# A change to a kernel

A Trainium2 kernel in raw Bass. Each change is traced through the code before it is run; then its result is given, and at the end why.

## The inputs

The reference program's inputs, by name, type and shape:

~~~text
x: float32 [16, 64, 512]
ctx_1024: float32 [16, 1601, 256]
L0_xattn_Wq: float32 [512, 512]
L0_xattn_bq: float32 [512]
L0_xattn_Wk: float32 [256, 512]
L0_xattn_bk: float32 [512]
L0_xattn_Wv: float32 [256, 512]
L0_xattn_bv: float32 [512]
L0_xattn_Wkv_dca: float32 [256, 1024]
L0_xattn_bkv_dca: float32 [1024]
L0_xattn_qn_w: float32 [32]
L0_xattn_qn_b: float32 [32]
L0_xattn_kn_w: float32 [32]
L0_xattn_kn_b: float32 [32]
L0_xattn_kn_dca_w: float32 [32]
L0_xattn_kn_dca_b: float32 [32]
L0_xattn_Wo: float32 [512, 512]
L0_xattn_bo: float32 [512]
L0_attn_q_project: float32 [2048, 512]
L0_attn_k_project: float32 [512, 512]
L0_attn_v_project: float32 [512, 512]
L0_attn_q_bias: float32 [2048]
L0_attn_k_bias: float32 [512]
L0_attn_v_bias: float32 [512]
L0_attn_o_project: float32 [512, 2048]
L0_attn_ln_weight: float32 [512]
L0_ffn_router_w: float32 [8, 512]
L0_ffn_w1: float32 [2048, 512]
L0_ffn_b1: float32 [2048]
L0_ffn_w2: float32 [512, 2048]
L0_ffn_b2: float32 [512]
~~~

## The kernel

This version passes the check below. Parts that the changes do not touch are left out, as marked.

~~~python
from contextlib import ExitStack
import numpy as np
import concourse.bass as bass
from concourse import mybir
F32 = mybir.dt.float32
I32 = mybir.dt.int32
F32R = mybir.dt.float32r
ALU = mybir.AluOpType
ACT = mybir.ActivationFunctionType
AX = mybir.AxisListType
P = 128
B, S, H = 16, 64, 512
# ... lines 13 to 36 left out
KTS = (KTILES + 1) // 2
# ... lines 38 to 54 left out
def stage_a(nc, qT, ident, a):
    with ExitStack() as ctx:
# ... lines 57 to 98 left out
        def _(dve):
            v = nc.vector
            link = chain(dve, s_ch)
            def normalise(hf):
                ts = range(hf * HT, (hf + 1) * HT)
                for t in ts:
                    if t % 2 == 0:
                        dve.wait_ge(s_x[t // 2], 16)
                    link(v.bn_stats(stats[:, t, :], x[:, t, :]))
                for t in ts:
                    link(v.bn_aggr(mv[:, t, :], stats[:, t, :]))
                of = slice(hf * HT, (hf + 1) * HT)
                link(v.tensor_scalar(v1[:, of], mv[:, of, 1], LN_EPS, None, ALU.add))
                rsqrt(link, v, v1[:, of], r1[:, of], t1[:, of])
                for t in ts:
                    v.tensor_scalar(xn[:, t, :], x[:, t, :], mv[:, t, 0:1], r1[:, t:t + 1],
                                    ALU.subtract, ALU.mult).then_inc(xn_ready, 1)
# ... lines 116 to 122 left out
                sqh = sq[:, :, :].rearrange("p t (h d) -> p (t h) d", d=XD)[:, of, :]
                link(v.tensor_reduce(qm[:, of], heads, AX.X, ALU.add))
                link(v.tensor_scalar(qm[:, of], qm[:, of], -1.0 / XD, None, ALU.mult))
                mean = qm[:, of].rearrange("p (n o) -> p n o", o=1).broadcast_to([P, HT * XH, XD])
                v.tensor_tensor(heads, heads, mean, ALU.add).then_inc(q_centred, 1)
                dve.wait_ge(q_squared, hf + 1)
                link(v.tensor_reduce(qv[:, of], sqh, AX.X, ALU.add))
                link(v.tensor_scalar(qv[:, of], qv[:, of], 1.0 / XD, QK_EPS, ALU.mult, ALU.add))
                rsqrt(link, v, qv[:, of], qr[:, of], qt[:, of])
                for t in range(hf * HT, (hf + 1) * HT):
                    ht = q[:, t, :].rearrange("p (h d) -> p h d", d=XD)
                    rt = qr[:, t * XH:(t + 1) * XH].rearrange("p (n o) -> p n o", o=1).broadcast_to([P, XH, XD])
                    v.tensor_tensor(ht, ht, rt, ALU.mult).then_inc(qn_ready, 1)
            normalise(0)
            normalise(1)
            dve.wait_ge(s_w, 80)
            queries(0)
            queries(1)
        @block.scalar
        def _(act):
            def transposed(t):
                act.wait_ge(xT_ready, t + 1)
                if t >= 2:
                    act.wait_ge(q_ready, t - 1)
                nc.scalar.activation(xnT[:, t % 2, :, :].rearrange("p c n -> p (c n)"), ps_t[t % 2][:, :],
                                     ACT.Copy).then_inc(xT_copied, 1)
            def squares(hf):
                act.wait_ge(q_centred, hf + 1)
                of = slice(hf * HT, (hf + 1) * HT)
                nc.scalar.activation(sq[:, of, :], q[:, of, :], ACT.Square).then_inc(q_squared, 1)
            for t in range(TILES):
                transposed(t)
            squares(0)
            act.wait_ge(s_w, 80)
            for t in range(TILES):
                if t == HT:
                    squares(1)
                act.wait_ge(qT_ready, t + 1)
                nc.scalar.activation(qT[:, :, t * P:(t + 1) * P],
                                     ps_t[t % 2][:, :].rearrange("p (g n) -> p g n", n=P), ACT.Identity,
                                     bias=qnb[:, 0:1], scale=qnw[:, 0:1]).then_inc(qT_copied, 1)
        @block.tensor
        def _(pe):
            pe.wait_ge(s_w, 80)
            def project(t):
                pe.wait_ge(xT_copied, t + 1)
                if t >= 4:
                    pe.wait_ge(q_copied, t - 3)
                for c in range(HC):
                    last = nc.tensor.matmul(ps_q[t % 4][:, :], xnT[:, t % 2, c, :], wq[:, c, :],
                                            start=c == 0, stop=c == HC - 1)
                last.then_inc(q_ready, 1)
            for t in range(TILES):
                pe.wait_ge(xn_ready, t + 1)
                if t >= 2:
                    pe.wait_ge(xT_copied, t - 1)
                for c in range(HC):
                    last = nc.tensor.transpose(ps_t[t % 2][:, c * P:(c + 1) * P], xn[:, t, c * P:(c + 1) * P],
                                               ident[:, :])
                last.then_inc(xT_ready, 1)
                if t:
                    project(t - 1)
            project(TILES - 1)
            for t in range(TILES):
                pe.wait_ge(qn_ready, t + 1)
                pe.wait_ge(xT_copied, TILES)
                if t >= 2:
                    pe.wait_ge(qT_copied, t - 1)
                for g in range(HC):
                    last = nc.tensor.transpose(ps_t[t % 2][:, g * P:(g + 1) * P], q[:, t, g * P:(g + 1) * P],
                                               ident[:, :])
                last.then_inc(qT_ready, 1)
def bank_uses(more):
    order = [("V", m) for m in range(KTS)]
    if more:
        order += [("K", m) for m in range(KTS)]
    order += [("P", s) for s in range(AHEAD)]
    for s in range(STEPS):
        if more:
            order += [("T", j) for j in range(KTS) if KEY_STEPS[j] == s]
# ... lines 203 to 209 stand in the diff
        def sb(name, shape, dt=F32):
            return ctx.enter_context(nc.sbuf_tensor(name, shape, dt))
        def sem(name):
            return ctx.enter_context(nc.semaphore(name))
        HW = 8 * XD
        yh, yl = sb("yh", [P, KDC, KCOLS], F32R), sb("yl", [P, KDC, KCOLS], F32R)
        yraw = sb("yraw", [P, 2, KDC, 4 * P])
        yd = sb("yd", [P, KDC, LAST])
        wh, wl = sb("wh", [P, KDC, 2, 2 * HW], F32R), sb("wl", [P, KDC, 2, 2 * HW], F32R)
        wd = sb("w_dca", [P, KDC, 2, 2 * HW])
        bkm = sb("bk_main", [P, 2, HW])
        bkd = sb("bk_dca", [P, 2, HW])
        cols = sb("cols", [P, 12])
        mean_w, mean_b = sb("mean_w", [P, 2 * KDC, 8]), sb("mean_b", [P, 2 * 8])
        Kc = sb("Kc", [P, KTILES, HW])
        Sq = sb("Sq", [P, KTILES, HW])
        Kf = sb("Kf", [P, 2, 2, 2 * P])
        kTh, kTl = sb("kTh", [P, 2, KCOLS], F32R), sb("kTl", [P, 2, KCOLS], F32R)
        Vh, Vl = sb("Vh", [P, KTILES, HW], F32R), sb("Vl", [P, KTILES, HW], F32R)
        qb = sb("qb", [P, 2, 2, P])
        qbh, qbl = sb("qbh", [P, 2, 2, P], F32R), sb("qbl", [P, 2, 2, P], F32R)
        Pr = sb("Pr", [P, PAIRS, KCOLS])
        PTh, PTl = sb("PTh", [P, AHEAD, 4 * P], F32R), sb("PTl", [P, AHEAD, 4 * P], F32R)
        nb = sb("nb", [P, PAIRS, 4])
        nbs = sb("nbs", [P, PAIRS, 2])
        sums = sb("sums", [P, PAIRS, 3])
        linv = sb("linv", [P, PAIRS, 2])
        NV = KTILES * 8
        var, rst, ntmp = sb("var", [P, NV]), sb("rst", [P, NV]), sb("ntmp", [P, NV])
        ps_s = ctx.enter_context(nc.psum_tensor("ps_s", [P, 4, 512], F32))
        ps_w = [ctx.enter_context(nc.psum_tensor(f"ps_w{i}", [P, 512], F32)) for i in range(3)]
        ps_v = ctx.enter_context(nc.psum_tensor("ps_v", [P, 512], F32))
        s_w = sem("b_w")
        s_y = [sem(f"b_y{c}") for c in range(4)]
        s_q = sem("b_q")
        dve_chain = sem("dve_chain")
        centred = sem("centred")
        w_ready, pads_zero, yh_ready, y_split = sem("w_ready"), sem("pads_zero"), sem("yh_ready"), sem("y_split")
        filled, read = [sem(f"filled{i}") for i in range(3)], [sem(f"read{i}") for i in range(3)]
        s_done, bias_ready, exp_done, linv_ready, p_scaled = (
            sem("s_done"), sem("bias_ready"), sem("exp_done"), sem("linv_ready"), sem("p_scaled"))
        vh_ready, kf_ready, kh_ready, kl_ready = sem("vh_ready"), sem("kf_ready"), sem("kh_ready"), sem("kl_ready")
        sq_done, sums_done, var_ready, kn_ready = sem("sq_done"), sem("sums_done"), sem("var_ready"), sem("kn_ready")
        ph_ready, pv_done, ctx_copied, qb_ready = sem("ph_ready"), sem("pv_done"), sem("ctx_copied"), sem("qb_ready")
        Y0 = tuple(range(0, KTILES, 4))
        block = ctx.enter_context(nc.Block())
        def units(body, fori):
            with fori(0, B - 1) as i:
                body(i * 2, 0, True)
                body(i * 2, 1, True)
            body(2 * (B - 1), 0, True)
            body(2 * (B - 1), 1, False)
        FULL, ENDING = bank_uses(True), bank_uses(False)
        IN_SLOT = [len(range(i, len(FULL), 3)) for i in range(3)]
        IN_PROLOGUE = [len(range(i, len(PROLOGUE), 3)) for i in range(3)]
        def use(U, kind, j, more=True):
            if U is None:
                n = PROLOGUE.index((kind, j))
                return n % 3, n // 3
            n = (FULL if more else ENDING).index((kind, j))
            bank = n % 3
            return bank, U * IN_SLOT[bank] + (IN_PROLOGUE[bank] + n // 3)
        def tiles_of(m):
            return range(2 * m, min(2 * m + 2, KTILES))
        def rows_of(t):
            return P if t < KT_FULL else LAST
        @block.sync
        def _(sp):
            wraw = Pr[:, 0:2, :].rearrange("p a n -> p (a n)")[:, 0:4 * 2 * HW]
            sp.dma_start(wraw, a["wm"].rearrange("p c f n -> p (c f n)")).then_inc(s_w, 16)
            for dst, name in ((wd, "wd"), (bkm, "bkm"), (bkd, "bkd"), (cols, "cols")):
                sp.dma_start(dst[tuple([slice(None)] * len(dst.shape))], a[name]).then_inc(s_w, 16)
            def load(c, yb):
                if c < 3:
                    sp.dma_start(yraw[:, c % 2, :, :], yb[:, :, c * 4 * P:(c + 1) * 4 * P]).then_inc(s_y[c], 16)
                else:
                    sp.dma_start(yd[:, :, :], yb[:, :, KT_FULL * P:KCOLS]).then_inc(s_y[c], 16)
            def queries(par, at):
                for i in range(4):
                    r, c = slice(32 * i, 32 * i + 32), slice(64 * (i % 2), 64 * (i % 2) + 64)
# ... lines 290 to 320 left out
        def _(pe):
# ... lines 322 to 348 left out
            def key_transposes(b, n, W, j):
                pe.wait_ge(kn_ready, W * KTS + (j + 1))
# ... lines 351 to 363 left out
            def slot(u0, par, more):
# ... lines 365 to 427 left out
                for s in range(STEPS):
                    weigh(s)
                    for j in range(KTS):
                        if more and KEY_STEPS[j] == s:
# ... lines 432 to 436 left out
        def _(dve):
# ... lines 438 to 476 left out
            def square_sums(W, t0, t1):
                dve.wait_ge(sq_done, W * 2 + (1 if t1 <= CHUNKS[0][1] else 2))
# ... lines 479 to 482 left out
            def root_start(c):
                x, y, t = var[:, columns(c)], rst[:, columns(c)], ntmp[:, columns(c)]
                link(v.tensor_scalar(x, x, 1.0 / XD, QK_EPS, ALU.mult, ALU.add))
                link(v.tensor_scalar(t.bitcast(I32), x.bitcast(I32), 1, None, ALU.logical_shift_right))
                link(v.tensor_scalar(y.bitcast(I32), t.bitcast(I32), -1.0, 1597463007.0, ALU.mult, ALU.add))
            def root_step(c, last):
                x, y, t = var[:, columns(c)], rst[:, columns(c)], ntmp[:, columns(c)]
                link(v.tensor_tensor(t, y, y, ALU.mult))
                link(v.scalar_tensor_tensor(t, t, -0.5, x, ALU.mult, ALU.mult))
                step = v.scalar_tensor_tensor(y, t, 1.5, y, ALU.add, ALU.mult)
                if last:
                    step.then_inc(var_ready, 1)
                else:
                    link(step)
            def keys_high(W, j):
                dve.wait_ge(kf_ready, W * KTS + (j + 1))
                n = 2 * P if j < KTS - 1 else LAST
                v.tensor_copy(kTh[:, :, j * 256:j * 256 + n], Kf[:, j % 2, :, 0:n]).then_inc(kh_ready, 1)
            def queries(W):
                dve.wait_ge(s_q, W * 64 + 64)
# ... lines 503 to 509 left out
            for c in range(2):
                root_start(c)
                for i in range(3):
                    root_step(c, i == 2)
# ... lines 514 to 517 left out
            def slot(u0, par, more):
# ... lines 519 to 522 left out
                def values_low(m):
                    b, n = use(U, "V", m, more)
                    dve.wait_ge(vh_ready, U * KTS + (m + 1))
                    if m < KTS - 1:
                        v.tensor_tensor(Vl[:, 2 * m:2 * m + 2, :], ps_w[b][:, :].rearrange("p (t n) -> p t n", n=HW),
                                        Vh[:, 2 * m:2 * m + 2, :].bitcast(F32), ALU.subtract).then_inc(read[b], 1)
                    else:
                        for r, c0 in ((slice(0, 64), 0), (slice(64, LAST), HW)):
                            last = v.tensor_tensor(Vl[r, KT_FULL, :], ps_w[b][r, c0:c0 + HW],
                                                   Vh[r, KT_FULL, :].bitcast(F32), ALU.subtract)
                        last.then_inc(read[b], 1)
                def maxima(p):
                    done = lambda part: U * 3 * PAIRS + (3 * p + part)
                    dve.wait_ge(s_done, done(1))
                    v.tensor_reduce(nb[:, p, 0:1], ps_s[:, 0:2, 0:SCH], AX.XY, ALU.max, negate=True)
                    dve.wait_ge(s_done, done(2))
                    link(v.tensor_reduce(nb[:, p, 1:2], ps_s[:, 2, 0:SCH], AX.X, ALU.max, negate=True))
                    v.tensor_tensor(nb[:, p, 0:1], nb[:, p, 0:1], nb[:, p, 1:2], ALU.min)
                    dve.wait_ge(s_done, done(3))
                    v.tensor_reduce(nb[:, p, 2:3], ps_s[:, 3, 0:MAIN3], AX.X, ALU.max, negate=True)
                    link(v.tensor_reduce(nb[:, p, 3:4], ps_s[:, 3, DCA_AT - 3 * SCH:SCH], AX.X, ALU.max,
                                         negate=True))
                    v.tensor_scalar(nbs[:, p, 0:1], nb[:, p, 0:1], nb[:, p, 2:3], XSCALE, ALU.min, ALU.mult)
                    v.tensor_scalar(nbs[:, p, 1:2], nb[:, p, 3:4], XSCALE, None,
                                    ALU.mult).then_inc(bias_ready, 1)
                def inverse(p):
                    dve.wait_ge(exp_done, U * 8 + (2 * p + 4))
                    link(v.tensor_tensor(sums[:, p, 0:1], sums[:, p, 0:1], sums[:, p, 2:3], ALU.add))
                    v.reciprocal(linv[:, p, :], sums[:, p, 0:2]).then_inc(linv_ready, 1)
                def keys(m):
                    if more:
                        key_bias(*use(U, "K", m), 1 - par, m)
                def low(s):
                    b, _ = use(U, "P", s, more)
                    dve.wait_ge(ph_ready, U * STEPS + (s + 1))
                    n, c1 = (P, 512) if s % KTS < KTS - 1 else (LAST, 256)
                    v.tensor_tensor(PTl[0:n, s % AHEAD, 0:c1], ps_w[b][0:n, 0:c1],
                                    PTh[0:n, s % AHEAD, 0:c1].bitcast(F32), ALU.subtract).then_inc(read[b], 1)
                def context(g):
                    dve.wait_ge(pv_done, U * 2 + (g + 1))
                    gg = 2 * par + g
                    for i in range(4):
                        r = slice(32 * i, 32 * i + 32)
                        last = v.tensor_scalar(up[r, gg, bass.ds(u0 * 32, S)], ps_v[r, 64 * i:64 * i + 64],
                                               cols[r, 4 + gg:5 + gg], cols[r, 8 + gg:9 + gg], ALU.add, ALU.add)
                    last.then_inc(ctx_copied, 1)
                for m in range(0, 3):
                    values_low(m)
                maxima(0)
                for m in range(3, KTS):
                    values_low(m)
                inverse(0)
                maxima(1)
                for m in range(0, 3):
                    keys(m)
                inverse(1)
                maxima(2)
                keys(3)
                keys(4)
                keys(5)
                inverse(2)
                maxima(3)
                keys(6)
                low(0)
                if more:
                    square_sums(U + 1, 0, 4)
                low(1)
                if more:
                    square_sums(U + 1, 4, 8)
                low(2)
                if more:
                    root_start(0)
                inverse(3)
                low(3)
                if more:
                    root_step(0, False)
                if more:
                    root_step(0, False)
                low(4)
                if more:
                    root_step(0, True)
                low(5)
                low(6)
# ... lines 606 to 620 stand in the diff
                    while more and high < KTS and KEY_STEPS[high] + AHEAD <= s + 0:
                        keys_high(U + 1, high)
# ... lines 623 to 628 stand in the diff
                        keys_high(U + 1, j)
                context(1)
                if more:
                    assert made[0] == (par + 1) * LINKS, made
            LINKS = 3 * PAIRS + 3 + 2 * (3 + 8) + 1
            units(slot, dve.Fori)
        @block.scalar
        def _(act):
            s_ = nc.scalar
            def y_high(c, batch):
                act.wait_ge(s_y[c], batch * 16 + 16)
                src = yraw[:, c % 2, :, :] if c < 3 else yd[:, :, :]
                s_.activation(yh[:, :, Y0[c] * P:min((Y0[c] + 4) * P, KCOLS)], src, ACT.Copy).then_inc(yh_ready, 1)
            def squares(W, c, b, n):
                t0, t1 = CHUNKS[c]
                act.wait_ge(read[b], n + 1)
                s_.activation(Sq[:, t0:t1, :], Kc[:, t0:t1, :], ACT.Square).then_inc(sq_done, 1)
            def keys_out(b, n, W, j):
                act.wait_ge(filled[b], n + 1)
                if not (isinstance(W, int) and W == 0 and j < 2):
                    act.wait_ge(kl_ready, W * KTS + (j - 1))
                src = ps_w[b][:, :].rearrange("p (g n) -> p g n", g=2)
                if j < KTS - 1:
                    s_.activation(Kf[:, j % 2, :, :], src, ACT.Identity, scale=cols[:, 0:1],
                                  bias=cols[:, 1:2]).then_inc(kf_ready, 1)
                else:
                    s_.activation(Kf[:, j % 2, :, 0:64], src[:, :, 0:64], ACT.Identity, scale=cols[:, 0:1],
                                  bias=cols[:, 1:2])
                    s_.activation(Kf[:, j % 2, :, 64:LAST], src[:, :, 64:LAST], ACT.Identity, scale=cols[:, 2:3],
                                  bias=cols[:, 3:4]).then_inc(kf_ready, 1)
                act.wait_ge(kf_ready, W * KTS + (j + 1))
                act.sem_inc(read[b], 1)
            for c in range(4):
                y_high(c, 0)
            act.wait_ge(w_ready, 1)
            squares(0, 0, *use(None, "K", 3))
            squares(0, 1, *use(None, "K", KTS - 1))
            for j in range(KTS):
                keys_out(*use(None, "T", j), 0, j)
            s_.activation(sums[:, 0, :], nb[:, 0, 0:3], ACT.Copy).then_inc(exp_done, 2)
            def slot(u0, par, more):
                U = u0 + par
                def values(m):
                    b, n = use(U, "V", m, more)
                    act.wait_ge(filled[b], n + 1)
                    if m < KTS - 1:
                        s_.activation(Vh[:, 2 * m:2 * m + 2, :], ps_w[b][:, :].rearrange("p (t n) -> p t n", n=HW),
                                      ACT.Copy).then_inc(vh_ready, 1)
                    else:
                        s_.activation(Vh[0:64, KT_FULL, :], ps_w[b][0:64, 0:HW], ACT.Copy)
                        s_.activation(Vh[64:LAST, KT_FULL, :], ps_w[b][64:LAST, HW:2 * HW],
                                      ACT.Copy).then_inc(vh_ready, 1)
                def next_y(c):
                    if par == 1 and more:
                        y_high(c, u0 // 2 + 1)
                def exps(p):
                    act.wait_ge(bias_ready, U * PAIRS + (p + 1))
                    s_.activation(Pr[:, p, 0:3 * SCH].rearrange("p (c n) -> p c n", n=SCH), ps_s[:, 0:3, 0:SCH],
                                  ACT.Exp, bias=nbs[:, p, 0:1], scale=XSCALE, accum_out=sums[:, p, 0:1]).then_inc(exp_done, 1)
                    s_.activation(Pr[:, p, 3 * SCH:MAIN], ps_s[:, 3, 0:MAIN3], ACT.Exp, bias=nbs[:, p, 0:1],
                                  scale=XSCALE, accum_out=sums[:, p, 2:3])
                    s_.activation(Pr[:, p, DCA_AT:KCOLS], ps_s[:, 3, DCA_AT - 3 * SCH:SCH], ACT.Exp,
                                  bias=nbs[:, p, 1:2], scale=XSCALE, accum_out=sums[:, p, 1:2]).then_inc(exp_done, 1)
                def high(s):
                    b, n = use(U, "P", s, more)
                    act.wait_ge(filled[b], n + 1)
                    r, c1 = (P, 512) if s % KTS < KTS - 1 else (LAST, 256)
                    s_.activation(PTh[0:r, s % AHEAD, 0:c1], ps_w[b][0:r, 0:c1], ACT.Copy).then_inc(ph_ready, 1)
                values(0)
                values(1)
                next_y(0)
                values(2)
                values(3)
                exps(0)
                next_y(1)
                values(4)
                values(5)
                values(6)
                next_y(2)
                exps(1)
                next_y(3)
                exps(2)
                if more:
                    squares(U + 1, 0, *use(U, "K", 3))
                high(0)
                high(1)
                exps(3)
                if more:
                    squares(U + 1, 1, *use(U, "K", KTS - 1))
                high(2)
                high(3)
                out = 0
                for s in range(4, STEPS + 3):
                    while more and out < KTS and KEY_STEPS[out] + AHEAD <= s:
                        keys_out(*use(U, "T", out), U + 1, out)
                        out += 1
                    if s < STEPS:
                        high(s)
            units(slot, act.Fori)
        @block.gpsimd
        def _(pool):
            g_ = nc.gpsimd
            def y_low(c, batch4):
                pool.wait_ge(yh_ready, batch4 + (c + 1))
                src = yraw[:, c % 2, :, :] if c < 3 else yd[:, :, :]
                at = slice(Y0[c] * P, min((Y0[c] + 4) * P, KCOLS))
                g_.tensor_tensor(yl[:, :, at], src, yh[:, :, at].bitcast(F32), ALU.subtract).then_inc(y_split, 1)
            def normalise(W, j):
                for c in range(2):
                    if 2 * j == CHUNKS[c][0]:
                        pool.wait_ge(var_ready, W * 2 + (c + 1))
                n = len(tiles_of(j))
                kh = Kc[:, 2 * j:2 * j + n, :].rearrange("p t (h d) -> p (t h) d", d=XD)
                rr = rst[:, 16 * j:(2 * j + n) * 8].rearrange("p (h o) -> p h o", o=1)
                g_.tensor_tensor(kh, kh, rr.broadcast_to([P, n * 8, XD]), ALU.mult).then_inc(kn_ready, 1)
            def keys_low(W, j):
                pool.wait_ge(kh_ready, W * KTS + (j + 1))
                n = 2 * P if j < KTS - 1 else LAST
                at = slice(j * 256, j * 256 + n)
                g_.tensor_tensor(kTl[:, :, at], Kf[:, j % 2, :, 0:n], kTh[:, :, at].bitcast(F32),
                                 ALU.subtract).then_inc(kl_ready, 1)
            def norm_and_low(W):
                for j in range(4):
                    normalise(W, j)
                for j in range(KTS):
                    keys_low(W, j)
                    if j + 4 < KTS:
                        normalise(W, j + 4)
            for c in range(4):
                y_low(c, 0)
            norm_and_low(0)
            def slot(u0, par, more):
                U = u0 + par
                def next_y(c):
                    if par == 1 and more:
                        y_low(c, u0 * 2 + 4)
                def scale(p):
                    pool.wait_ge(linv_ready, U * PAIRS + (p + 1))
                    g_.tensor_tensor(Pr[:, p, DCA_AT:KCOLS], Pr[:, p, DCA_AT:KCOLS],
                                     linv[:, p, 1:2].broadcast_to([P, DCA]), ALU.mult)
                    g_.tensor_scalar(Pr[:, p, 0:MAIN], Pr[:, p, 0:MAIN], linv[:, p, 0:1], 1.0,
                                     ALU.mult, ALU.mult).then_inc(p_scaled, 1)
                next_y(0)
                next_y(1)
                scale(0)
                next_y(2)
                next_y(3)
                scale(1)
                scale(2)
                scale(3)
                if more:
                    norm_and_low(U + 1)
            units(slot, pool.Fori)
def stage_c_norms(nc, x, ctxT, hT, hTh, hTl, wqk, s_wqk, ident, a):
    with ExitStack() as ctx:
        def sb(name, shape):
            return ctx.enter_context(nc.sbuf_tensor(name, shape, F32))
        def sem(name):
            return ctx.enter_context(nc.semaphore(name))
        wo = sb("wo", [P, HC, H])
        bo = sb("bo", [P, H])
        lnw = sb("lnw", [P, H])
        h = sb("h", [P, TILES, H])
        hs = sb("hs", [P, H])
        stats = sb("stats_c", [P, TILES, 6])
        mv = sb("mv_c", [P, TILES, 2])
        v1, r1, t1 = sb("v1_c", [P, TILES]), sb("r1_c", [P, TILES]), sb("t1_c", [P, TILES])
        ss, r2 = sb("ss_c", [P, TILES]), sb("r2_c", [P, TILES])
        ps_o = [ctx.enter_context(nc.psum_tensor(f"c_o{i}", [P, H], F32)) for i in range(4)]
        ps_t = [ctx.enter_context(nc.psum_tensor(f"c_t{i}", [P, H], F32)) for i in range(2)]
        s_wo, s_x, s_ch = sem("c_wo"), [sem(f"c_x{i}") for i in range(2)], sem("c_chain")
        xb_ready, o_done, o_added, h_ready, sq_done = (
            sem("xb_ready"), sem("o_done"), sem("o_added"), sem("h_ready"), sem("c_sq"))
        hn_ready, hT_done, hTh_ready, hTl_ready = sem("hn_ready"), sem("hT_done"), sem("hTh_ready"), sem("hTl_ready")
        block = ctx.enter_context(nc.Block())
        HT = TILES // 2
        @block.sync
        def _(sp):
            sp.dma_start(wo[:, :, :], a["wo"]).then_inc(s_wo, 16)
            sp.dma_start(bo[:, :], a["bo"]).then_inc(s_x[0], 16)
            sp.dma_start(x[:, 0:HT, :], a["x"][:, 0:HT, :]).then_inc(s_x[0], 16)
            sp.dma_start(x[:, HT:TILES, :], a["x"][:, HT:TILES, :]).then_inc(s_x[1], 16)
            sp.dma_start(lnw[:, :], a["lnw"]).then_inc(s_x[1], 16)
            for i in range(2):
                sp.dma_start(wqk[:, i, :, :], a["wqk"][:, :, 4 * i * D:4 * (i + 1) * D]).then_inc(s_wqk[i], 16)
        @block.tensor
        def _(pe):
            pe.wait_ge(s_wo, 16)
            for t in range(TILES):
                if t >= 4:
                    pe.wait_ge(o_added, t - 3)
                for g in range(HC):
                    last = nc.tensor.matmul(ps_o[t % 4][:, :], ctxT[:, g, t * P:(t + 1) * P], wo[:, g, :],
                                            start=g == 0, stop=g == HC - 1)
                last.then_inc(o_done, 1)
            for t in range(TILES):
                pe.wait_ge(hn_ready, t + 1)
                if t >= 2:
                    pe.wait_ge(hTl_ready, t - 1)
                for c in range(HC):
                    last = nc.tensor.transpose(ps_t[t % 2][:, c * P:(c + 1) * P], h[:, t, c * P:(c + 1) * P],
                                               ident[:, :])
                last.then_inc(hT_done, 1)
        @block.vector
        def _(dve):
            v = nc.vector
            link = chain(dve, s_ch)
            def of(hf):
                return slice(hf * HT, (hf + 1) * HT)
            def bias(hf):
                dve.wait_ge(s_x[hf], 32)
# ... lines 840 to 1520 left out
~~~

## The check

Each version is built for the chip and then run in the instruction-level simulator with its race detector on. The run must end, and the outputs must be finite and agree with the reference within bounds. A version can fail by a data race, a semaphore race, a deadlock, NaN or inf, wrong values, a read of memory that it has not written, or a refusal by the build. The simulator fills memory that was never written with NaN and refuses most reads of bytes that still belong to an earlier tile.

## Change 1, to the kernel above

~~~diff
--- before.py
+++ after.py
@@ -203,7 +203,7 @@
         if s + AHEAD < STEPS:
             order.append(("P", s + AHEAD))
     return order
-KEY_STEPS = (6, 6, 7, 8, 10, 11, 12)
+KEY_STEPS = (6, 6, 7, 8, 11, 12, 13)
 PROLOGUE = [("K", m) for m in range(KTS)] + [("T", j) for j in range(KTS)]
 def stage_b(nc, up, ident, a):
     with ExitStack() as ctx:
@@ -606,15 +606,7 @@
                 if more:
                     square_sums(U + 1, 8, 13)
                 low(7)
-                if more:
-                    root_start(1)
-                if more:
-                    root_step(1, False)
                 low(8)
-                if more:
-                    root_step(1, False)
-                if more:
-                    root_step(1, True)
                 context(0)
                 high = 0
                 for s in range(9, STEPS + 1):
@@ -623,6 +615,10 @@
                         high += 1
                     if s < STEPS:
                         low(s)
+                    if more and s == 9:
+                        root_start(1)
+                    if more and s in (10, 11, 12):
+                        root_step(1, s == 12)
                 if more:
                     queries(U + 1)
                     for j in range(high, KTS):
~~~

### Trace

1. The diff in order.
 - Hunk 1: `KEY_STEPS` goes from `(6, 6, 7, 8, 10, 11, 12)` to `(6, 6, 7, 8, 11, 12, 13)`. It moves key transposes 4, 5 and 6 in `bank_uses`, in the PE loop and in the ACT loop, and keys 4 and 5 in the DVE loop. It touches the `ps_w` banks, `filled`, `read`, `kf_ready`, `kh_ready`.
 - Hunk 2: the vector `slot` loses `root_start(1)` and three `root_step(1, ...)` calls around `low(7)` and `low(8)`. They touch `var`, `rst`, `ntmp`, `dve_chain` and `var_ready`.
 - Hunk 3: the same calls return inside `for s in range(9, STEPS + 1)`, after `low(s)`: `root_start(1)` at s = 9, steps at s = 10, 11, 12, the last one raising `var_ready`.

2. Sizes. `KEY_STEPS` is indexed by `range(KTS)`, and seven entries with `keys(0..6)` give KTS = 7. `s % KTS` over two groups in `context(0)` and `context(1)` suggests STEPS = 14. AHEAD is defined in lines left out. The ACT range `range(4, STEPS + 3)` fits AHEAD = 3, since the last possible key step, STEPS - 1 = 13, then gives 13 + 3 = 16 = STEPS + 2. AHEAD = 3 is taken below, and step 7 asks whether the result depends on it.

3. Does hunk 1 lose a use or break the bank order? The new tail of FULL is T0 T1 P9, T2 P10, T3 P11, P12, P13, T4, T5, T6. ACT emits `keys_out(out)` when `KEY_STEPS[out] + AHEAD <= s`, ahead of `high(s)`: keys 0 and 1 at s = 9, key 2 at 10, key 3 at 11, keys 4, 5, 6 at 14, 15, 16. That is the order of FULL, and 16 is the last trip. On DVE, keys 0 and 1 go at s = 9, key 2 at 10, key 3 at 11, key 4 at 14; 5 and 6 follow `queries(U + 1)`. Every key is emitted once on both engines, so the counts agree.

4. Does the link count still satisfy `assert made[0] == (par + 1) * LINKS`? The calls are `root_start` with 3 links and steps with 3, 3 and 2, which is 11, the `3 + 8` in LINKS. The trips s = 9 to 12 all lie in 9 to 14. The number is unchanged, so the assertion has no new cause to fire.

5. Who needs the moved result? `var_ready` is raised by `step.then_inc(var_ready, 1)` and awaited by Pool in `normalise`: `if 2 * j == CHUNKS[c][0]: pool.wait_ge(var_ready, W * 2 + (c + 1))`. The definition of CHUNKS is left out, but the printed calls place its split. `square_sums(U + 1, 4, 8)` takes the first threshold only if `t1 <= CHUNKS[0][1]`, `square_sums(U + 1, 8, 13)` follows it, and `squares(U + 1, 0, *use(U, "K", 3))` awaits K use 3, that is tiles 0 to 7. Chunk 1 therefore starts at tile 8, and `normalise(W, 4)` is the one that waits.
 For U = 0, W = 1, the value wanted is 1 * 2 + 2 = 4. The prologue supplies 2 and `root_step(0, True)` the third. The fourth is only the last step of chunk 1, now at s = 12.

6. What sits behind that wait on Pool? `norm_and_low` issues normalise 0 to 3, then `keys_low(0)`, `normalise(4)`, `keys_low(1)`, `normalise(5)` and so on. So `keys_low(1)` cannot pass before `normalise(4)`, since its wait stands earlier in the same instruction stream. `keys_low(1)` supplies the second `kl_ready` of W = 1, value 1 * 7 + 2 = 9.
 Who waits for 9? ACT, in `keys_out`: `act.wait_ge(kl_ready, W * KTS + (j - 1))`. With W = 1: j = 2 wants 8, met by `keys_low(0)`; j = 3 wants 9. `keys_out(3)` runs at ACT s = 11, before `high(11)`.
 The exemption `isinstance(W, int) and W == 0 and j < 2` does not cover j = 3.

7. Run the DVE from s = 9.
 - s = 9: `keys_high(1, 0)` and `keys_high(1, 1)` wait for `kf_ready` 8 and 9, given by `keys_out(0)` and `keys_out(1)`, whose `kl_ready` thresholds are 6 and 7, met by the seven of W = 0. Then `low(9)` and `root_start(1)`. Pool runs `keys_low(0)`, reaching `kl_ready` 8, and stops at `normalise(4)` with `var_ready` at 3.
 - s = 10: `keys_high(1, 2)` wants `kf_ready` 10, given by `keys_out(2)` with `kl_ready` 8. Then `low(10)` and the first root step of chunk 1.
 - s = 11: `keys_high(1, 3)` wants `kf_ready` 11, from `keys_out(3)`. That one wants `kl_ready` 9, from `keys_low(1)`, behind `normalise(4)`, which wants `var_ready` 4. The fourth increment belongs to the DVE's s = 12 trip, after this very wait.
 Is there another path? `low(11)` needs `ph_ready` from `high(11)`, which ACT issues after `keys_out(3)`, so that side is shut too. No other printed line raises `kl_ready`, `kf_ready` or `var_ready`.
 With AHEAD = 2 or 4, `keys_out(3)` and `keys_high(3)` fall at s = 10 or 12, still ahead of the last root step, so the cycle does not depend on AHEAD = 3.

8. Was the cycle absent before? The removed block ended right after `low(8)`, before the s = 9 trip. The chain `low(8)` needs only `high(8)`, which precedes every `keys_out` of the slot. `normalise(4)` then passed before `keys_out(3)` was reached, so the passing code is consistent with this trace.

9. Do the remaining moves add a race? `rst`, `var` and `ntmp` of chunk 1 use the same columns as before, linked by `dve_chain`. Between the steps stand only `keys_high` and `low`, which touch `kTh`, `Kf`, `PTh`, `PTl` and `ps_w`, so no bytes are shared. Pool's reads of `rst` for chunk 1 still stand behind `var_ready`. The Trainium skill's account of hangs names unsatisfiable semaphore waits as a first cause, which is the form found here.

10. Weighing. The only fault found is the ring DVE `keys_high(3)`, ACT `keys_out(3)`, Pool `keys_low(1)` behind `normalise(4)`, DVE last `root_step(1, True)`. It depends on program order alone, so it closes on every schedule, in the first slot with `more` true. No race or wrong value is met earlier. The forecast is a deadlock in which DVE, ACT and Pool wait on each other.

Verdict before the run: it deadlocks (chance of passing: 3 in 100).

### Result

The version deadlocked.

~~~text
DeadlockException: Deadlock detected!
simulate(): machine quiescent with 12 timeline(s) still parked — deadlock:
  Core 0: PL waits for DVE, DVE waits for ACT, ACT waits for PL.
  The program has branches, so an instruction said to be still to come may never run.
  Core 0: PL is stuck at I-4561 (TensorTensor, kernel.py:739): var_ready (Sem145) is 3 and must be >= 4. DVE I-2940 (TensorScalarPtr, kernel.py:492) adds 1 on each pass of its loop, and DVE is stuck in that loop at I-3046; 5 more instructions would add to it.
  Core 0: DVE is stuck at I-3046 (TensorCopy, kernel.py:500): kf_ready (Sem140) is 10 and must be >= 11. ACT I-4056 (Activation, kernel.py:648) adds 1 on each pass of its loop, and ACT is stuck in that loop at I-4087; 20 more instructions would add to it.
  Core 0: ACT is stuck at I-4087 (Activation, kernel.py:648): kl_ready (Sem142) is 8 and must be >= 9. PL I-4557 (TensorTensor, kernel.py:744) adds 1 on each pass of its loop, and PL is stuck in that loo
~~~

## Trying a fix

Steps 6 and 7 found this ring. The message gives Pool var_ready 3 of 4, DVE kf_ready 10 of 11 and ACT kl_ready 8 of 9; its last line is cut. The repair must raise the fourth var_ready before `keys_high(U + 1, 3)`.

~~~diff
--- before.py
+++ after.py
@@ -618,6 +618,8 @@
                     if more and s == 9:
                         root_start(1)
-                    if more and s in (10, 11, 12):
-                        root_step(1, s == 12)
+                    if more and s in (9, 10):
+                        root_step(1, False)
+                    if more and s == 10:
+                        root_step(1, True)
                 if more:
                     queries(U + 1)
~~~

The last root step now ends trip 10, before the wait for key 3 in trip 11. Trips 9 and 10 need only keys 0 to 2, whose kl_ready thresholds stop at 8, so Pool can then pass tile pair 4. The link total stays 11. The later transposes 4 to 6 wait on work this releases. Two risks remain: AHEAD is likely 3, and with 2 the wait would come in trip 10; the omitted PE lines could hide another ring. Chance of passing: 88 in 100.

The patched version passed the check.

The run confirms that the ring is gone and no second fault shows; the patched version was not run on a chip. The patch cures the fault. It gives up part of the spread: the root steps end in trip 10, not 12. The statement that the repair must raise the fourth `var_ready` before `keys_high(U + 1, 3)` is too strong: issuing `keys_low(1)` ahead of `normalise(4)` on Pool could also break the ring. AHEAD = 3 is a guess at a left-out line.

## Why change 1 failed

The rule comes from the code: each wait blocks what follows it in its engine's stream, so a producer placed behind a wait that needs its own result never runs. Before the change, chunk 1's root finished before the s = 9 trip, ahead of every key wait in the slot's loop. The same waits would stop a chip (not run); the Trainium skill's hang notes list unsatisfiable semaphore waits as a cause.

The trace in hindsight. The forecast was right. The deciding steps 6 and 7 hold, and the message confirms their values.

Steps 2 and 3 assumed AHEAD = 3 and STEPS = 14, and step 5 inferred CHUNKS; those lines are left out. The result fits them, and step 7 showed the ring for AHEAD 2 or 4 as well. The message's counts belong to W = 1, so the ring closes at the first body with `more` true. Step 8 says that `normalise(4)` passed before `keys_out(3)` was reached; the code fixes only that the root steps precede every key wait of the DVE's loop, and ACT may already stand at `keys_out(3)` when Pool passes. Step 9's absence of a further race fits the patched version, which keeps the root steps in the loop but ends them in trip 10.

To carry over. When a producer is moved later in one engine's loop, list the waits now ahead of it, and on each consumer engine list what is queued behind the wait it satisfies; if one of the earlier waits cannot be met without that queued work, directly or through other engines, the program deadlocks.
